# A change to a kernel

A Trainium2 kernel in raw Bass. Each change is traced through the code before it is run; then its result is given, and at the end why.

## The inputs

From the reference program:

~~~python
kernel_name = 'mk_gnn_resnorm_d4_gnn_r8_4a4dd9'
~~~

The reference program's inputs, by name, type and shape:

~~~text
x: float32 [6250, 128]
src: int32 [106250]
dst: int32 [106250]
edge_attr_64: float32 [106250, 64]
node_vec: float32 [6250]
L0_gnn_Wrel1: float32 [512, 128]
L0_gnn_brel1: float32 [512]
L0_gnn_Wroot1: float32 [512, 128]
L0_gnn_g1: float32 [512]
L0_gnn_b1: float32 [512]
L0_gnn_Wrel2: float32 [512, 512]
L0_gnn_brel2: float32 [512]
L0_gnn_Wroot2: float32 [512, 512]
L0_gnn_g2: float32 [512]
L0_gnn_b2: float32 [512]
L0_gnn_Wcls: float32 [128, 512]
L0_gnn_bcls: float32 [128]
L1_gnn_W1: float32 [128, 128]
L1_gnn_b1: float32 [128]
L1_gnn_W2: float32 [128, 128]
L3_gnn_Wl: float32 [128, 128]
L3_gnn_bl: float32 [128]
L3_gnn_Wr: float32 [128, 128]
L3_gnn_br: float32 [128]
L3_gnn_We: float32 [64, 128]
L3_gnn_att: float32 [4, 32]
L3_gnn_bias_out: float32 [128]
L3_gnn_gn_weight: float32 [128]
L3_gnn_gn_bias: float32 [128]
L3_gnn_gn_mean_scale: float32 [128]
~~~

## The kernel

This version passes the check below. Parts that the changes do not touch are left out, as marked.

~~~python
import concourse.bass as bass
from concourse import mybir
from contextlib import ExitStack
F32 = mybir.dt.float32
BF16 = mybir.dt.bfloat16
I32 = mybir.dt.int32
ALU = mybir.AluOpType
ACT = mybir.ActivationFunctionType
AX = mybir.AxisListType
N = 6250
E = 106250
F = 128
DH = 512
DE = 64
HEADS = 4
C = F // HEADS
FN = F + 1
FH = F + HEADS
P = 128
NT = -(-N // P)
NTP = NT + NT % 2
# ... lines 22 to 25 left out
U = 16
# ... lines 27 to 36 left out
BLK = TURNS3
HJ = HEADS * BLK
LEN = U3 * P
FX = F + 2 * HEADS + DE
# ... lines 41 to 45 left out
EPS = 1e-5
W = 2 * F + 1
def wait(eng, sem, value):
    if isinstance(value, int) and value <= 0:
        return
    eng.wait_ge(sem, value)
def turns(eng, body, n, last=0):
    body(0)
    with eng.Fori(1, n) as it:
        body(it)
class Memory:
    def __init__(self, nc, ctx):
        self.nc, self.ctx, self.sems = nc, ctx, []
# ... lines 59 to 63 left out
    def sb(self, name, shape, dt=F32):
        return self.ctx.enter_context(self.nc.sbuf_tensor(name, shape, dt))
    def bank(self, name):
        return self.ctx.enter_context(self.nc.psum_tensor(name, [P, 512], F32))
    def sem(self, name):
        self.sems.append(self.nc.alloc_semaphore(name))
        return self.sems[-1]
# ... lines 71 to 74 left out
def prepare(nc, g, a):
    with ExitStack() as ctx:
# ... lines 77 to 102 left out
        s_x = m.sem("s_x")
# ... lines 104 to 119 left out
        with nc.Block() as block:
            @block.gpsimd
            def _(p):
# ... lines 123 to 138 left out
                p.affine_select(out=g.ident[:, :], in_=g.ident[:, :], compare_op=ALU.not_equal, fill=1.0,
                                base=0, pattern=[[-1, P]], channel_multiplier=1).then_inc(s_init, 1)
# ... lines 141 to 216 left out
                def link(ins):
                    step(ins)
                    v.wait_ge(s_v, done)
# ... lines 220 to 263 left out
def max_pass(nc, g, tag, table, acc, clear=False):
    with ExitStack() as ctx:
# ... lines 266 to 285 left out
        s_go = m.sem(f"s_go{tag}")
# ... lines 287 to 304 left out
        with nc.Block() as block:
# ... lines 306 to 324 left out
                def body(it):
                    for h in range(2):
                        if not isinstance(it, int):
                            s.wait_ge(s_run, it * NG - NG + 2 * h + 2)
                        rows = g.d0flat[bass.ds(it * (U * P) + h * (U * P // 2), U * P // 2)]
                        s.dma_start(reset[:, h, :], rows.partition_broadcast(P)).then_inc(s_rst[h], 16)
                    if clear:
                        s.dma_start(g.M[bass.ds(it * P, P), 0:NT * P], zero[:, :]).then_inc(s_clear, 16)
# ... lines 333 to 384 left out
                def body(it):
                    for q in range(NG):
                        G = it * NG + q
                        for lag, stage in ((3, select), (1, transposed), (2, back)):
                            if not (isinstance(it, int) and q < lag):
                                stage(G - lag, (q - lag) % NG)
# ... lines 391 to 399 left out
            def _(v):
# ... lines 401 to 421 left out
                def add(G, q, k, T):
                    if k == 0:
                        wait(v, s_sel, G + 1)
                    wait(v, s_acc, G * GS + k)
                    to = acc[:, bass.ds(T[k] * P, P)]
                    v.tensor_tensor(to, to, sel[q % 2][:, k * P:(k + 1) * P], ALU.add).then_inc(s_acc, 1)
# ... lines 428 to 444 left out
                def step(it, q, last=0):
# ... lines 446 to 448 left out
                    at = lambda lag: (G - lag, (q - lag) % NG)
# ... lines 450 to 453 left out
                    if new:
# ... lines 455 to 457 left out
                        T = tiles_of(G, tregs)
# ... lines 459 to 470 left out
                    if new:
# ... lines 472 to 475 left out
                        v.tensor_tensor(nd[:, :], posd[:, :], poss, ALU.subtract).then_inc(s_c, 1)
# ... lines 477 to 488 left out
                    if new:
                        v.wait_ge(s_c, G * NCH + 3)
                        v.reciprocal(wn[:, :], dz[:, :]).then_inc(s_c, 1)
# ... lines 492 to 494 left out
                    if new:
                        v.wait_ge(s_c, G * NCH + 4)
                        v.scalar_tensor_tensor(out=w2[:, q % 2, :], in0=nd[:, :], scalar=0.0, in1=wn[:, :],
                                               op0=ALU.is_equal, op1=ALU.subtract).then_inc(s_c, 1)
                def body(it):
                    for q in range(NG):
                        step(it, q)
# ... lines 502 to 506 left out
        self.sem, self.names = sem, names
    def value(self, it, name, j):
        return it * (2 * len(self.names)) + 2 * self.names.index(name) + j + 1
    def wait(self, eng, it, name, j):
        eng.wait_ge(self.sem, self.value(it, name, j))
class Chain:
    def __init__(self, eng, sem, it, per):
        self.eng, self.sem, self.base, self.per, self.n = eng, sem, it * per, per, 0
    def link(self, ins):
        self.n += 1
        ins.then_inc(self.sem, 1)
        self.eng.wait_ge(self.sem, self.base + self.n)
    def end(self):
        assert self.n == self.per, (self.n, self.per)
def nodes_layernorm(v, ch, x, tmp, mean, var, s_root):
    ch.link(v.tensor_reduce(mean, x, AX.X, ALU.add))
    ch.link(v.tensor_scalar(mean, mean, 1.0 / F, None, ALU.mult))
    ch.link(v.tensor_tensor(x, x, bc_last(mean, F), ALU.subtract))
    ch.link(v.tensor_tensor(tmp, x, x, ALU.mult))
    ch.link(v.tensor_reduce(var, tmp, AX.X, ALU.add))
    ch.link(v.tensor_scalar(var, var, 1.0 / F, EPS, ALU.mult, ALU.add))
    ready = ch.n
    v.wait_ge(s_root, 1)
    ch.link(v.reciprocal(var, var))
    ch.link(v.tensor_tensor(x, x, bc_last(var, F), ALU.mult))
    return ready
def root_of_variance(block, ready, s, var, s_root):
    @block.scalar
    def _(e):
        e.wait_ge(s, ready)
        e.activation(var[:, :], var[:, :], ACT.Sqrt).then_inc(s_root, 1)
HALF_TILES = NTP // 2
HT = -(-ET // NTP)
def layer0(nc, g, a, tag, first, second):
    both = first and second
    with ExitStack() as ctx:
        m = Memory(nc, ctx)
        KD = DH // P
        sb = lambda name, shape: m.sb(name + tag, shape)
# ... lines 546 to 549 left out
        w12 = sb("w12", [P, 2, F])
        vec = {n: sb(n, [P, DH]) for n in ("brel1", "g1", "b1", "brel2", "g2", "b2")}
        vec.update({n: sb(n, [P, F]) for n in ("bcls", "L1b1")})
        xs, xT = sb("xs", [P, 2, F]), sb("xT", [P, 2, P])
        low, finite = sb("low", [P, 2, P]), sb("finite", [P, 2, P])
        agg = sb("agg", [P, 2, P])
        h = [sb(f"h{i}", [P, 2, DH]) for i in range(2)]
        hT = [sb(f"hT{i}", [P, 2, DH]) for i in range(2)]
# ... lines 558 to 564 stand in the diff
        big = [m.bank(f"big{tag}{j}") for j in range(2)]
        small = [m.bank(f"small{tag}{j}") for j in range(2)]
        s_w = m.sem("s_w" + tag)
        s_load = [m.sem(f"s_load{tag}{j}") for j in range(2)]
        s_store = [m.sem(f"s_store{tag}{j}") for j in range(2)]
        s_chain = m.sem("s_chain" + tag)
        if both:
            keyb = g.posb[:, 0:2 * (HT + 2) * P].rearrange("p (i w) -> p i w", i=2)
# ... lines 573 to 580 left out
        s_go = m.sem("s_go" + tag)
        pe_names, act_names, dve_names = [], [], []
        if first:
            pe_names += ["xT", "h1", "h1T"]
            act_names += ["xs", "xT", "root1", "h1T"] + ([] if both else ["hr"])
            dve_names += ["agg", "var1", "h1"]
        if second:
            pe_names += ["h2", "h2T", "cls", "yT", "x12"]
            act_names += ["root2", "h2T", "rooty", "yT", "x2"]
            dve_names += ([] if both else ["agg2"]) + ["var2", "h2", "vary", "y", "x12"]
        pe = Events(m.sem("s_pe" + tag), pe_names)
        act = Events(m.sem("s_act" + tag), act_names)
        dve = Events(m.sem("s_dve" + tag), dve_names)
        LINKS = 2 * ((2 + 6) * first + 2 * (second and not both) + (6 + 6 + 1) * second)
# ... lines 595 to 601 left out
        with nc.Block() as block:
            if both:
                @block.gpsimd
                def _(p):
                    def body(it):
                        for i in range(2):
                            p.wait_ge(s_cv, (it * 2 + i + 1) * 4)
                            p.sem_inc(s_go, 1)
                            for k in range(HT):
                                p.indirect_dma_start(out=g.M.rearrange("d s -> (d s)").unsqueeze(1),
                                                     out_offset=bass.IndirectOffsetOnAxis(ap=place[:, i, k:k + 1], axis=0),
                                                     in_=cnt[:, i, k:k + 1], in_offset=None).then_inc(s_put[i], 16)
                    turns(p, body, HALF_TILES)
            @block.sync
            def _(s):
                for to, of in loads:
                    s.dma_start(to, of).then_inc(s_w, 16)
                def body(it):
                    if both:
                        for i in range(2):
                            if not isinstance(it, int):
# ... lines 623 to 625 left out
                    for j in range(2):
                        T = it * 2 + j
                        if first and not both:
                            act.wait(s, it, "h1T", j)
                            s.dma_start(g.hT[bass.ds(T * P, P), :], hT[0][:, j, :]).then_inc(s_store[j], 16)
                            act.wait(s, it, "hr", j)
                            for q in range(KD):
                                s.dma_start(g.hq[q][bass.ds(T * P, P), 0:F], hr[:, j, q * F:(q + 1) * F]
                                            ).then_inc(s_store[j], 16)
                        if second:
                            if not both:
                                if not isinstance(it, int):
                                    pe.wait(s, it - 1, "h2", j)
                                s.dma_start(hT[0][:, j, :], g.hT[bass.ds(T * P, P), :]).then_inc(s_load[j], 16)
# ... lines 640 to 646 stand in the diff
                turns(s, body, HALF_TILES)
                if both:
# ... lines 649 to 656 stand in the diff
                    for j in range(2):
                        dve.wait(s, it, name, j)
                        s.activation(root[:, i, j:j + 1], mv[:, i, j, 1:2], ACT.Sqrt).then_inc(act.sem, 1)
                def body(it):
                    J = range(2)
                    if first:
                        for j in J:
                            s.activation(xs[:, j, :], g.xflat[:, bass.ds((it * 2 + j) * F, F)], ACT.Copy
                                         ).then_inc(act.sem, 1)
                        for j in J:
                            pe.wait(s, it, "xT", j)
                            s.activation(xT[:, j, :], tr[j][:, 0:P], ACT.Copy).then_inc(act.sem, 1)
                        roots(it, "var1", 0)
                        for j in J:
                            pe.wait(s, it, "h1T", j)
                            if not both and not isinstance(it, int):
                                s.wait_ge(s_store[j], it * (16 * (1 + KD)))
                            s.activation(hT[0][:, j, :], tr[j][:, :], ACT.Relu).then_inc(act.sem, 1)
                        if not both:
# ... lines 676 to 678 left out
                    if second:
                        roots(it, "var2", 1)
                        for j in J:
                            pe.wait(s, it, "h2T", j)
                            s.activation(hT[1][:, j, :], tr[j][:, :], ACT.Relu).then_inc(act.sem, 1)
                        roots(it, "vary", 2)
                        for j in J:
                            pe.wait(s, it, "yT", j)
# ... lines 687 to 695 stand in the diff
                t.wait_ge(s_w, 16 * len(loads))
                def body(it):
                    J = range(2)
                    later = not isinstance(it, int)
                    if first:
                        for j in J:
                            act.wait(t, it, "xs", j)
                            if later and not both:
# ... lines 704 to 716 left out
                    if second:
                        for j in J:
                            if both:
# ... lines 720 to 723 left out
                            for k in range(KD):
                                ins = t.matmul(big[j][:, :], hT[0][:, j, k * P:(k + 1) * P], wroot2[:, k, :],
                                               start=k == 0, stop=both and k == KD - 1)
                            if not both:
# ... lines 728 to 736 left out
                        for j in J:
                            act.wait(t, it, "h2T", j)
                            if later:
                                act.wait(t, it - 1, "x2", j)
# ... lines 741 to 753 left out
            def _(v):
                v.wait_ge(s_w, 16 * len(loads))
                def body(it):
# ... lines 757 to 759 left out
                    def count(n):
                        if not both:
                            return
                        for c in range(counted[0], counted[0] + n):
# ... lines 764 to 773 left out
                            if k == HT - 1:
# ... lines 775 to 777 left out
                                at = bass.ds((it * 2 + i) * HT, HT)
# ... lines 779 to 781 left out
                                v.tensor_tensor(move[:, :], move[:, :], g.other[:, at], ALU.bitwise_and).then_inc(s_cv, 1)
                                v.wait_ge(s_cv, (it * 2 + i) * 4 + 3)
                                v.tensor_tensor(place[:, i, :], g.place[:, at], move[:, :], ALU.bitwise_xor).then_inc(s_cv, 1)
                        counted[0] += n
                    def stats(j, i, x):
                        ch.link(v.bn_stats(st[:, i, j, :], x))
                        v.sem_inc(s_go, 1)
                        ch.link(v.bn_aggr(mv[:, i, j, :], st[:, i, j, :]))
                        v.tensor_scalar(mv[:, i, j, 1:2], mv[:, i, j, 1:2], EPS, None, ALU.add).then_inc(dve.sem, 1)
                    def norm(j, i, x, root_of):
                        act.wait(v, it, root_of, j)
                        ch.link(v.reciprocal(mv[:, i, j, 1:2], root[:, i, j:j + 1]))
                        ch.link(v.tensor_scalar(x, x, mv[:, i, j, 0:1], mv[:, i, j, 1:2], ALU.subtract, ALU.mult))
# ... lines 795 to 806 left out
                    if first:
                        for j in J:
                            part = g.accT[:, bass.ds((it * 2 + j) * P, P)]
# ... lines 810 to 812 left out
                            v.tensor_tensor(agg[:, j, :], finite[:, j, :], part, ALU.mult).then_inc(dve.sem, 1)
                        affine(0, "h1", ("brel1", "g1", "b1"), "root1")
                    if second:
# ... lines 816 to 837 left out
                        for j in J:
                            pe.wait(v, it, "x12", j)
                            to = g.yflat[:, bass.ds((it * 2 + j) * F, F)]
# ... lines 841 to 852 left out
            def _(v):
                v.memset(half[:, :, :], 0.5).then_inc(s_half, 1)
            @block.sync
            def _(s):
                s.wait_ge(s_half, 1)
                for q in range(DH // F):
                    s.dma_start(g.hq[q][:, F:2 * F].rearrange("(t p) f -> p t f", p=P), half[:, :, :]).then_inc(s_out, 16)
                    s.dma_start(g.hq[q][0:N, 2 * F:2 * F + 1], a["node_vec"].unsqueeze(1)).then_inc(s_out, 16)
                s.wait_ge(s_out, 32 * (DH // F))
# ... lines 862 to 866 left out
            def _(s):
                s.dma_start(g.agg2[q, :, :], g.accT).then_inc(s_k, 16)
                s.wait_ge(s_k, 16)
def all_have_equal(nc, g):
    CH = 512
# ... lines 872 to 897 left out
            def _(t):
                for c, (lo, n) in enumerate(chunks):
                    t.wait_ge(s_v, max(1, c))
                    t.matmul(shown[c % 2][:, 0:n], g.ones[:, :], high[:, lo:lo + n], start=True, stop=True
                             ).then_inc(s_t, 1)
def sum_pass(nc, g, tag, table, acc):
    with ExitStack() as ctx:
# ... lines 905 to 909 left out
        s_idx, s_go = m.sem(f"s_idx{tag}"), m.sem(f"s_go{tag}")
# ... lines 911 to 914 left out
        with nc.Block() as block:
# ... lines 916 to 947 left out
            def _(v):
# ... lines 949 to 955 left out
                def add(G, q):
                    v.load(regs, g.T[0:1, bass.ds(G * GS, GS)])
                    T = [v.snap(r, min_val=0, max_val=NT - 1) for r in regs]
                    wait(v, s_sel, G + 1)
                    for k in range(GS):
                        wait(v, s_acc, G * GS + k)
                        to = acc[:, bass.ds(T[k] * FN, FN)]
# ... lines 963 to 978 left out
def finish1(nc, g, tag):
    with ExitStack() as ctx:
        m = Memory(nc, ctx)
        mean, var = m.sb("mean1" + tag, [P, NTP]), m.sb("var1" + tag, [P, NTP])
        acc = g.acc[:, :].rearrange("p (t f) -> p t f", f=FN)
        s, s_root = m.sem("s_fin1" + tag), m.sem("s_root1" + tag)
# ... lines 985 to 987 left out
            def _(v):
                ch = Chain(v, s, 0, 0)
                ch.link(v.tensor_copy(g.deg[:, :], acc[:, :, F]))
                ch.link(v.tensor_tensor(g.y[:, :, :], g.y[:, :, :], bc_last(g.deg[:, :], F), ALU.mult))
                ch.link(v.tensor_tensor(g.xflat, g.xflat, g.yflat, ALU.add))
                ch.link(v.tensor_tensor(g.x[:, :, :], g.x[:, :, :], acc[:, :, 0:F], ALU.add))
                ready.append(nodes_layernorm(v, ch, g.x[:, :, :], g.y[:, :, :], mean[:, :], var[:, :], s_root))
            root_of_variance(block, ready[0], s, var, s_root)
CHAINS = 8
def scatter_pass(nc, g):
    HP = U * P // 2
    with ExitStack() as ctx:
# ... lines 1000 to 1008 left out
        before = m.sb("before2", [P, GS])
# ... lines 1010 to 1027 left out
        s_add = [m.sem(f"s_add2{i}") for i in range(CHAINS)]
        s_go = m.sem("s_go2")
        LK = 4
        with nc.Block() as block:
            @block.gpsimd
            def _(p):
# ... lines 1034 to 1036 left out
                p.affine_select(out=lower[:, :], in_=lower[:, :], compare_op=ALU.is_gt, fill=0.0,
                                base=0, pattern=[[-1, P]], channel_multiplier=1).then_inc(s_ini, 1)
# ... lines 1039 to 1058 left out
            def _(s):
# ... lines 1060 to 1062 left out
                def body(it):
                    for h in range(2):
                        if not isinstance(it, int):
                            s.wait_ge(s_same, it * NG - NG + 2 * h + 2)
                        at = bass.ds(it * (U * P) + h * HP, HP)
                        s.dma_start(dstb[:, h, :], g.drelflat[at].partition_broadcast(P)).then_inc(s_b[h], 16)
                        s.dma_start(srcb[:, h, :], g.srcflat[at].partition_broadcast(P)).then_inc(s_b[h], 16)
# ... lines 1070 to 1076 left out
                def body(it):
                    for q in range(NG):
                        G = it * NG + q
                        wait(s, s_v, G + 1)
                        wait(s, s_s, G - 1)
                        s.activation(val[:, q % 2, :], vps[q % 2][:, :], ACT.Copy).then_inc(s_vc, 1)
                        if not (isinstance(it, int) and q < 1):
                            sums(G - 1, (q - 1) % NG)
# ... lines 1085 to 1087 left out
            def _(t):
# ... lines 1089 to 1097 left out
                def body(it):
                    for q in range(NG):
                        G = it * NG + q
                        t.load(regs, g.T[0:1, bass.ds(G * GS, GS)])
                        T = [t.snap(r, min_val=0, max_val=NT - 1) for r in regs]
# ... lines 1103 to 1113 left out
            def _(v):
# ... lines 1115 to 1117 left out
                def body(it):
                    for q in range(NG):
# ... lines 1120 to 1141 left out
                        v.tensor_scalar(far[:, :], srcs, spare[:, :], -1.0, ALU.subtract, ALU.mult).then_inc(s_c, 1)
# ... lines 1143 to 1150 left out
def add_sums(nc, g):
    with ExitStack() as ctx:
        m = Memory(nc, ctx)
        part = [m.sb(f"part{i}", [P, NTP, F]) for i in range(2)]
        s, s_ld = m.sem("s_fin2g"), [m.sem(f"s_ld2{i}") for i in range(2)]
        with nc.Block() as block:
            @block.sync
            def _(y):
                for c in range(CHAINS):
                    wait(y, s, c - 1)
                    y.dma_start(part[c % 2][:, :, :], g.sums[c][0:NP, :].rearrange("(t p) f -> p t f", p=P)
                                ).then_inc(s_ld[c % 2], 16)
            @block.vector
            def _(v):
                ch = Chain(v, s, 0, 0)
                for c in range(CHAINS):
                    v.wait_ge(s_ld[c % 2], 16 * (c // 2 + 1))
                    ch.link(v.tensor_tensor(g.x[:, :, :], g.x[:, :, :], part[c % 2][:, :, :], ALU.add))
def dense_tables(nc, g, a):
    with ExitStack() as ctx:
# ... lines 1171 to 1182 left out
        first, after = m.sb("first_t", [P, KB]), m.sb("after_t", [P, KB])
# ... lines 1184 to 1188 left out
        s_ini, s_ld = m.sem("s_init_t"), m.sem("s_ldt")
# ... lines 1190 to 1192 left out
        with nc.Block() as block:
            @block.gpsimd
            def _(p):
# ... lines 1196 to 1200 left out
                p.iota(spare[:, :], [[P, KB * P]], base=0, channel_multiplier=1).then_inc(s_ini, 1)
                p.memset(g.earlier[:, :], EARLIER).then_inc(s_ini, 1)
                p.wait_ge(s_ini, 7)
                p.affine_select(out=g.earlier[:, :], in_=g.earlier[:, :], compare_op=ALU.is_gt, fill=1.0,
                                base=P, pattern=[[-1, 3 * P]], channel_multiplier=1).then_inc(s_ini, 1)
            @block.sync
            def _(s):
                s.wait_ge(s_ini, 4)
                for to, name in ((dst_i, "dst"), (src_i, "src")):
                    s.dma_start(to[:, 0:ET // P, :], a[name][0:full * P].rearrange("(b p e) -> p b e", p=P, e=P)).then_inc(s_ld, 16)
                    s.dma_start(to[0:EF - full, ET // P, :],
                                a[name][full * P:EF * P].rearrange("(p e) -> p e", e=P)).then_inc(s_ld, 16)
                    s.dma_start(to[EF - full:EF - full + 1, ET // P, 0:EREM], a[name][EF * P:E].unsqueeze(0)).then_inc(s_ld, 16)
                s.dma_start(next_i[:, 0:ET // P], a["dst"][P:(full + 1) * P].rearrange("(b p e) -> p b e", p=P, e=P)[:, :, 0]
                            ).then_inc(s_ld, 16)
                s.dma_start(next_i[0:EF - full - 1, ET // P:ET // P + 1],
                            a["dst"][(full + 1) * P:EF * P].rearrange("(p e) -> p e", e=P)[:, 0:1]).then_inc(s_ld, 16)
                s.dma_start(next_i[EF - full - 1:EF - full, ET // P:ET // P + 1],
                            a["dst"][EF * P:EF * P + 1].unsqueeze(0)).then_inc(s_ld, 16)
# ... lines 1220 to 1225 left out
            def _(t):
                t.wait_ge(s_v, 16)
                i = 0
                for b in range(KB):
                    for of in (key, src_f, dst_f):
                        wait(t, s_cp, i - 1)
                        t.transpose(tr[i % 2][:, 0:P], of[:, b, :], g.ident[:, :]).then_inc(s_tr, 1)
                        i += 1
                t.matmul(badp[:, 0:1], g.ones[:, :], bad[:, :], start=True, stop=True).then_inc(s_bad, 1)
            @block.vector
            def _(v):
                ch = Chain(v, s_v, 0, 0)
                v.wait_ge(s_ld, 16 * 9)
# ... lines 1239 to 1247 left out
                ch.link(v.tensor_scalar(pad[:, :, :], dst_f[:, :, :], float(N), None, ALU.is_ge))
                ch.link(v.scalar_tensor_tensor(out=key[:, :, :], in0=pad[:, :, :], scalar=float(1 << 23), in1=key[:, :, :],
                                               op0=ALU.mult, op1=ALU.add))
                ch.link(v.tensor_scalar(first[:, :], dst_f[:, :, 0], float(N), None, ALU.min))
                ch.link(v.tensor_tensor(whole[:, :], first[:, :], dst_f[:, :, P - 1], ALU.is_equal))
                ch.link(v.tensor_scalar(after[:, :], next_i[:, :], float(N), None, ALU.min))
                ch.link(v.tensor_tensor(wide[:, :], after[:, :], first[:, :], ALU.subtract))
# ... lines 1255 to 1258 left out
                assert ch.n == 16
                i = 0
                for b in range(KB):
                    for to in (g.keycol[:, b * P:(b + 1) * P], cols_i[:, 0, b * P:(b + 1) * P], cols_i[:, 1, b * P:(b + 1) * P]):
                        v.wait_ge(s_tr, i + 1)
                        v.tensor_copy(to, tr[i % 2][:, 0:P]).then_inc(s_cp, 1)
                        i += 1
                v.wait_ge(s_cp, i)
                ch.link(v.tensor_scalar(mask[:, :], cols_i[:, 1, :], NT * P, -1, ALU.is_ge, ALU.mult))
                ch.link(v.tensor_scalar(cols_i[:, 1, :], cols_i[:, 1, :], 13, None, ALU.arith_shift_left))
                ch.link(v.tensor_tensor(g.place[:, :], cols_i[:, 0, :], cols_i[:, 1, :], ALU.bitwise_or))
                ch.link(v.tensor_scalar(spare_row[:, :], spare_row[:, :], 13, None, ALU.arith_shift_left))
                ch.link(v.tensor_tensor(spare[:, :], spare[:, :], spare_row[:, :], ALU.bitwise_or))
                ch.link(v.tensor_tensor(g.other[:, :], g.place[:, :], spare[:, :], ALU.bitwise_xor))
                ch.link(v.tensor_tensor(mask[:, :], mask[:, :], g.other[:, :], ALU.bitwise_and))
                ch.link(v.tensor_tensor(g.place[:, :], g.place[:, :], mask[:, :], ALU.bitwise_xor))
# ... lines 1275 to 1280 stand in the diff
    PAIRS = CH // 2
    assert NT == WC * CH + 1 and CH == 2 * PAIRS
    with ExitStack() as ctx:
        m = Memory(nc, ctx)
        x3 = m.sb("x3d", [P, NT, 3, F], BF16)
        part = 7
        rest = m.sb("restd", [P, 2, part, F])
        mat = m.sb("matd", [P, 2, NT, WC * P], BF16)
        ps = [m.bank(f"psd{i}") for i in range(4)]
        s_x, s_ld, s_pe, s_add = m.sem("s_xd"), [m.sem(f"s_ldd{i}") for i in range(2)], m.sem("s_ped"), m.sem("s_addd")
        tmp = m.sb("tmpd", [P, 4, F])
        with nc.Block() as block:
            @block.sync
            def _(s):
                def load(c, b, w):
                    s.dma_start(mat[:, b, :, 0:w * P],
                                g.M[0:NT * P, bass.ds(c * (WC * P), w * P)].rearrange("(t p) s -> p t s", p=P)
                                ).then_inc(s_ld[b], 16)
                def body(it):
                    for b in range(2):
                        wait(s, s_pe, (it * 2 + b - 1) * WC)
                        load(it * 2 + b, b, WC)
                load(0, 0, WC)
                load(1, 1, WC)
                with s.Fori(1, PAIRS) as it:
                    for b in range(2):
                        s.wait_ge(s_pe, (it * 2 + b - 1) * WC)
                        load(it * 2 + b, b, WC)
                s.wait_ge(s_pe, (CH - 1) * WC)
                load(CH, 0, 1)
            @block.tensor
            def _(t):
                t.wait_ge(s_x, 4 * NT // part)
                def tile(S, b, k):
                    wait(t, s_add, S - 3)
                    for T in range(NT):
                        ins = t.matmul(ps[k][:, 0:3 * F], mat[:, b, T, k * P:(k + 1) * P],
                                       x3[:, T, :, :].rearrange("p i f -> p (i f)"), start=T == 0, stop=T == NT - 1)
                    ins.then_inc(s_pe, 1)
                def body(it):
                    for b in range(2):
                        t.wait_ge(s_ld[b], 16 * (it + 1))
                        for k in range(WC):
                            tile((it * 2 + b) * WC + k, b, k)
                turns(t, body, PAIRS)
                t.wait_ge(s_ld[0], 16 * (PAIRS + 1))
                tile(CH * WC, 0, 0)
            @block.vector
            def _(v):
                n = 0
                def link(ins):
                    nonlocal n
                    ins.then_inc(s_x, 1)
                    n += 1
                for c in range(NT // part):
                    at = slice(c * part, (c + 1) * part)
                    r = rest[:, c % 2, :, :]
                    link(v.tensor_copy(x3[:, at, 0, :], g.x[:, at, :]))
                    v.wait_ge(s_x, n)
                    link(v.tensor_tensor(r, g.x[:, at, :], x3[:, at, 0, :], ALU.subtract))
                    v.wait_ge(s_x, n)
                    link(v.tensor_copy(x3[:, at, 1, :], r))
                    v.wait_ge(s_x, n)
                    link(v.tensor_tensor(x3[:, at, 2, :], r, x3[:, at, 1, :], ALU.subtract))
                v.wait_ge(s_x, n)
                assert n == 4 * NT // part
                def add(S, k):
                    to = g.xflat[:, bass.ds(S * F, F)]
                    v.wait_ge(s_pe, S + 1)
                    v.tensor_tensor(tmp[:, k, :], to, ps[k][:, 0:F], ALU.add).then_inc(s_x, 1)
                    v.wait_ge(s_x, S * 2 + 4 * NT // part + 1)
                    v.tensor_tensor(tmp[:, k, :], tmp[:, k, :], ps[k][:, F:2 * F], ALU.add).then_inc(s_x, 1)
                    v.wait_ge(s_x, S * 2 + 4 * NT // part + 2)
                    v.tensor_tensor(to, tmp[:, k, :], ps[k][:, 2 * F:3 * F], ALU.add).then_inc(s_add, 1)
                def body(it):
                    for i in range(2 * WC):
                        add(it * (2 * WC) + i, i % WC)
                turns(v, body, PAIRS)
                add(CH * WC, 0)
def finish2(nc, g):
    with ExitStack() as ctx:
        m = Memory(nc, ctx)
        mean, var = m.sb("mean2", [P, NTP]), m.sb("var2", [P, NTP])
        tmp = m.sb("tmp2", [P, NTP, F])
        ready, s_root, s_fin = [], m.sem("s_root2"), m.sem("s_fin2")
        with nc.Block() as block:
            @block.vector
            def _(v):
                ch = Chain(v, s_fin, 0, 0)
                ready.append(nodes_layernorm(v, ch, g.x[:, :, :], tmp[:, :, :], mean[:, :], var[:, :], s_root))
            root_of_variance(block, ready[0], s_fin, var, s_root)
def layer3_nodes(nc, g, a):
    with ExitStack() as ctx:
# ... lines 1374 to 1378 left out
        xr, rest = m.sb("xr3w", [P, 2, F]), m.sb("rest3", [P, 2, F])
# ... lines 1380 to 1382 left out
        s_store = [m.sem(f"s_store3{j}") for j in range(2)]
        pe = Events(m.sem("s_pe3"), ["xT", "lr"])
        act = Events(m.sem("s_act3"), ["xs", "xT"])
        dve = Events(m.sem("s_dve3"), ["xl", "xr", "hi", "rest", "mid", "lo"])
        with nc.Block() as block:
            @block.sync
            def _(s):
# ... lines 1390 to 1392 left out
                def body(it):
                    for j in range(2):
                        dve.wait(s, it, "xl", j)
                        s.dma_start(g.xl_rows[bass.ds((it * 2 + j) * P, P), :], xl[:, j, :]).then_inc(s_store[j], 16)
                    for j in range(2):
                        dve.wait(s, it, "xr", j)
                        s.dma_start(g.xr_rows[bass.ds((it * 2 + j) * P, P), :], xr[:, j, :]).then_inc(s_store[j], 16)
                turns(s, body, HALF_TILES)
                for j in range(2):
                    s.wait_ge(s_store[j], 32 * HALF_TILES)
            @block.scalar
            def _(s):
                def body(it):
                    for j in range(2):
                        if not isinstance(it, int):
                            pe.wait(s, it - 1, "xT", j)
                        s.activation(xs[:, j, :], g.xflat[:, bass.ds((it * 2 + j) * F, F)], ACT.Copy).then_inc(act.sem, 1)
                    for j in range(2):
                        pe.wait(s, it, "xT", j)
                        s.activation(xT[:, j, :], tr[j][:, 0:P], ACT.Copy).then_inc(act.sem, 1)
                turns(s, body, HALF_TILES)
# ... lines 1414 to 1428 left out
            def _(v):
                v.wait_ge(s_w, 64)
                def part(it, j, i):
# ... lines 1432 to 1454 left out
def score_pass(nc, g, a):
    HP = 2 * GS * P
    with ExitStack() as ctx:
# ... lines 1458 to 1481 left out
        s_go = m.sem("s_go3")
# ... lines 1483 to 1485 left out
        with nc.Block() as block:
# ... lines 1487 to 1549 left out
            def _(t):
                regs = [t.alloc_register(f"v3{j}") for j in range(GS)]
                def body(it):
                    for q in range(NG3):
                        G, c, b = it * NG3 + q, q % NG, q % 2
                        t.load(regs, g.T[0:1, bass.ds(G * GS, GS)])
                        T = [t.snap(r, min_val=0, max_val=NT - 1) for r in regs]
# ... lines 1557 to 1568 left out
            def _(v):
# ... lines 1570 to 1574 left out
                def heads(it, q):
                    G = it * NG3 + q
                    wait(v, s_w, G + 1)
                    to = g.score[:, :].rearrange("p (c h j) -> p c h j", h=HEADS, j=BLK)[:, GS * q:GS * (q + 1), :, bass.ds(it, 1)]
# ... lines 1579 to 1606 left out
                def body(it):
                    for q in range(NG3):
                        step(it, q)
                turns(v, body, TURNS3)
                step(TURNS3, 0, False)
def segment_weights(nc, g):
    with ExitStack() as ctx:
# ... lines 1614 to 1616 left out
        S = m.sb("S6", [HJ, LEN])
# ... lines 1618 to 1627 left out
        small = m.bank("small6")
# ... lines 1629 to 1637 left out
        with nc.Block() as block:
            @block.vector
            def _(v):
# ... lines 1641 to 1680 left out
                for b in range(Q):
                    part = slice(b * 4 * P, (b + 1) * 4 * P)
# ... lines 1683 to 1691 left out
            def _(s):
                for h in range(HEADS):
                    s.dma_start(reset[h * BLK:(h + 1) * BLK, 0:LEN],
                                g.d0row[0:SPX, :].rearrange("(j c) e -> j (c e)", c=U3)).then_inc(s_rst, 16)
# ... lines 1696 to 1734 left out
def self_loops(nc, g, a):
    with ExitStack() as ctx:
# ... lines 1737 to 1745 left out
        s_c, s_x, s_e = m.sem("s_cl"), m.sem("s_xln"), m.sem("s_el")
        pe = Events(m.sem("s_pel"), ["lT", "z"])
        act = Events(m.sem("s_actl"), ["ls", "lT", "z"])
        LINKS = 13
        s_go = m.sem("s_gol")
        acc = g.out[:, :].rearrange("p (t f) -> p t f", f=FX)
        with nc.Block() as block:
            @block.sync
            def _(s):
                s.dma_start(xl[:, :, :], g.xl_rows.rearrange("(t p) f -> p t f", p=P)).then_inc(s_x, 16)
                s.dma_start(xr[:, :, :], g.xr_rows.rearrange("(t p) f -> p t f", p=P)).then_inc(s_x, 16)
# ... lines 1757 to 1786 left out
            def _(v):
                ch = Chain(v, s_c, 0, 0)
                deg = g.deg[:, :]
# ... lines 1790 to 1809 left out
def weighted_pass(nc, g, a):
    with ExitStack() as ctx:
# ... lines 1812 to 1827 left out
        with nc.Block() as block:
            @block.sync
            def _(s):
                def body(it):
                    for q in range(NG3):
                        G, c = it * NG3 + q, q % NG
                        wait(s, s_val, G - NG + 1)
                        s.dma_start(rows[:, c, :].rearrange("p (k f) -> p k f", k=GS),
                                    g.rows[bass.ds(G * GS, GS), :, :].rearrange("k e f -> e k f")).then_inc(s_r[c], 16)
                turns(s, body, TURNS3)
# ... lines 1838 to 1879 left out
            def _(v):
# ... lines 1881 to 1883 left out
                def add(G, q):
                    v.load(regs, g.T[0:1, bass.ds(G * GS, GS)])
                    T = [v.snap(r, min_val=0, max_val=NT - 1) for r in regs]
                    wait(v, s_o, G + 1)
                    for k in range(GS):
                        wait(v, s_out, G * GS + k)
                        to = g.out[:, bass.ds(T[k] * FX, FX)]
                        v.tensor_tensor(to, to, ops[q % 2][k // 2][:, (k % 2) * FX:(k % 2 + 1) * FX], ALU.add
                                        ).then_inc(s_out, 1)
                def body(it):
                    for q in range(NG3):
                        G, c = it * NG3 + q, q % NG
                        wait(v, s_o, G - NG + 1)
                        v.tensor_tensor(hot[:, c, :, :], bc_mid(g.iota_n[:, :], GS),
                                        bc_last(g.drel[:, bass.ds(G * GS, GS)], P), ALU.is_equal).then_inc(s_hot, 1)
                        if not (isinstance(it, int) and q < 2):
                            add(G - 2, (q - 2) % NG)
# ... lines 1901 to 1903 left out
def finish3(nc, g, a):
    with ExitStack() as ctx:
# ... lines 1906 to 1916 left out
        s, s_w, s_root, s_sum, s_groot = m.sem("s5"), m.sem("s_w5"), m.sem("s_root5"), m.sem("s_sum5"), m.sem("s_gr5")
        ready = []
        with nc.Block() as block:
            @block.sync
            def _(e):
                e.dma_start(xl[:, :, :], g.xl_rows.rearrange("(t p) f -> p t f", p=P)).then_inc(s_w, 16)
                for n in names:
                    e.dma_start(vec[n][:, :], a["L3_gnn_" + n].partition_broadcast(P)).then_inc(s_w, 16)
            @block.vector
            def _(v):
# ... lines 1927 to 1929 left out
                acc = g.out[:, :].rearrange("p (t f) -> p t f", f=FX)
# ... lines 1931 to 1965 left out
            def _(t):
                for i, (bank, rows) in enumerate(((mp, out[:, :]), (vp, sqf))):
                    t.wait_ge(s, ready[i])
                    for T in range(NT):
                        w = g.valid if T == NT - 1 else g.ones
                        ins = t.matmul(bank[:, 0:F], w[:, :], rows[:, T * F:(T + 1) * F], start=T == 0, stop=T == NT - 1)
                    ins.then_inc(s_sum, 1)
            @block.scalar
            def _(e):
                e.wait_ge(s, ready[2])
                e.activation(scale[:, :], scale[:, :], ACT.Sqrt).then_inc(s_groot, 1)
                e.wait_ge(s, ready[3])
                e.activation(var[:, :], var[:, :], ACT.Sqrt).then_inc(s_root, 1)
# ... lines 1979 to 1986 left out
            def _(s):
                s.dma_start(g.We[:, :], a["L3_gnn_We"][:, :]).then_inc(s_w, 16)
                s.dma_start(g.att[:, :], a["L3_gnn_att"].rearrange("h c -> (h c)").partition_broadcast(P)).then_inc(s_w, 16)
                s.wait_ge(s_w, 32)
# ... lines 1991 to 2007 left out
def build(nc, a, out):
# ... lines 2009 to 2021 left out
    g.x2 = dram("x2", (NP, F))
    g.sums = [dram(f"sums{c}", (NP + P, F)) for c in range(CHAINS)]
    g.M = dram("edge_counts", (TURNS * P, PITCH), BF16)
# ... lines 2025 to 2028 left out
    with ExitStack() as ctx:
        ctx.enter_context(nc.allow_non_contiguous_dma(reason="columns of positions and node tiles, a few thousand words"))
# ... lines 2031 to 2034 left out
        g.T = m.sb("T", [1, SPX], I32)
# ... lines 2036 to 2042 left out
        g.deg = m.sb("deg", [P, NTP])
        g.x = m.sb("x_nodes", [P, NTP, F])
        g.xflat = g.x[:, :, :].rearrange("p t f -> p (t f)")
        with ExitStack() as c12:
            m12 = Memory(nc, c12)
            g.acc = m12.sb("acc", [P, NTP * FN])
            g.accT = g.acc[:, 0:NP]
            g.y = m12.sb("y_nodes", [P, NTP, F])
            g.yflat = g.y[:, :, :].rearrange("p t f -> p (t f)")
            with ExitStack() as c0:
                m0 = Memory(nc, c0)
# ... lines 2054 to 2057 left out
                with ExitStack() as cp:
                    g.posb = Memory(nc, cp).sb("posb", [P, NP])
                    prepare(nc, g, a)
                    dense_tables(nc, g, a)
                    max_pass(nc, g, "a", g.xp[0:N, :], g.accT, True)
                    all_have_equal(nc, g)
                    lack = nc.values_load(g.lack[0:1, 0:1], min_val=0, max_val=N + 2 * KB * P)
                    with nc.If(lack > 0):
# ... lines 2066 to 2068 left out
                        for q in range(DH // F):
                            max_pass(nc, g, f"q{q}", g.hq[q][0:N, :], g.accT)
                            keep_agg2(nc, g, q)
                        layer0(nc, g, a, "s", False, True)
                        sum_pass(nc, g, "1g", g.x2[0:N, :], g.acc[:, :])
                        finish1(nc, g, "g")
                        scatter_pass(nc, g)
                        add_sums(nc, g)
# ... lines 2077 to 2084 stand in the diff
        store(nc, g, out)
def store(nc, g, out):
    with ExitStack() as ctx:
        s_o = Memory(nc, ctx).sem("s_stored")
        with nc.Block() as block:
            @block.sync
            def _(s):
                s.dma_start(out[0:(NT - 1) * P, :].rearrange("(t p) f -> p t f", p=P), g.x[:, 0:NT - 1, :]).then_inc(s_o, 16)
                s.dma_start(out[(NT - 1) * P:N, :], g.x[0:N - (NT - 1) * P, NT - 1, :]).then_inc(s_o, 16)
                s.wait_ge(s_o, 32)
def kernel(**inputs):
# ... lines 2096 to 2102 left out
    for name, v in inputs.items():
        v = np.asarray(v)
        if name in transposed:
            v, name = v.T, transposed[name]
# ... lines 2107 to 2117 left out
    out = nc.dram_tensor("out", (N, F), F32, kind="ExternalOutput").ap()
# ... lines 2119 to 2121 left out
~~~

## The check

Each version is built for the chip and then run in the instruction-level simulator with its race detector on. The run must end, and the outputs must be finite and agree with the reference within bounds. A version can fail by a data race, a semaphore race, a deadlock, NaN or inf, wrong values, a read of memory that it has not written, or a refusal by the build. The simulator fills memory that was never written with NaN and refuses most reads of bytes that still belong to an earlier tile. The race detector takes semaphore waits and drains, with what follows from them, as order. Queue order serves between TensorE's matmuls and transposes, except in the row-tile case below; on another engine it does not order a compute instruction's write after an earlier compute instruction's read, whatever the distance. It also counts as data races, when nothing orders them, two engines on one PSUM bank and 32-partition quadrant, reads included; two matmuls from different row tiles of one tiling mode into one bank and quadrant; and two Pool instructions in which different Q7 cores both read or both write the same 16 partitions, the cores being counted from each operand's start partition. A wait on an engine's compute instruction covers its earlier compute instructions. Most reads of SBUF or PSUM bytes last written under another tensor's name are refused, padding included.

## Change 1, to the kernel above

~~~diff
--- before.py
+++ after.py
@@ -558,7 +558,7 @@
         hr = sb("hr", [P, 2, DH])
         agg2, low2 = sb("agg2", [P, 2, DH]), sb("low2", [P, 2, DH])
         y, yT = sb("y", [P, 2, F]), sb("yT", [P, 2, P])
-        x2 = sb("x2", [P, 2, F])
+        x2 = None if both else sb("x2", [P, 2, F])
         st, mv = sb("st", [P, 3, 2, 6]), sb("mv", [P, 3, 2, 2])
         root = sb("root", [P, 3, 2])
         tr = [m.bank(f"tr{tag}{j}") for j in range(2)]
@@ -640,7 +640,7 @@
                                 s.dma_start(agg2[:, j, :].rearrange("p (q n) -> p q n", q=KD),
                                             g.agg2[:, :, bass.ds(T * P, P)].rearrange("q p n -> p q n")
                                             ).then_inc(s_load[j], 16)
-                    if second:
+                    if second and not both:
                         for j in range(2):
                             act.wait(s, it, "x2", j)
                             s.dma_start(g.x2[bass.ds((it * 2 + j) * P, P), :], x2[:, j, :]).then_inc(s_store[j], 16)
@@ -649,8 +649,9 @@
                     for i in range(2):
                         s.wait_ge(s_put[i], 16 * HT * HALF_TILES)
                 per = 16 * HALF_TILES * (1 if second else 1 + KD)
-                for j in range(2):
-                    s.wait_ge(s_store[j], per)
+                if not both:
+                    for j in range(2):
+                        s.wait_ge(s_store[j], per)
             @block.scalar
             def _(s):
                 def roots(it, name, i):
@@ -687,9 +688,13 @@
                             s.activation(yT[:, j, :], tr[j][:, 0:P], ACT.Copy).then_inc(act.sem, 1)
                         for j in J:
                             dve.wait(s, it, "x12", j)
-                            if not isinstance(it, int):
-                                s.wait_ge(s_store[j], it * 16)
-                            s.activation(x2[:, j, :], small[j][:, F:2 * F], ACT.Copy).then_inc(act.sem, 1)
+                            if both:
+                                to = g.accT[:, bass.ds((it * 2 + j) * P, P)]
+                            else:
+                                to = x2[:, j, :]
+                                if not isinstance(it, int):
+                                    s.wait_ge(s_store[j], it * 16)
+                            s.activation(to, small[j][:, F:2 * F], ACT.Copy).then_inc(act.sem, 1)
                 turns(s, body, HALF_TILES)
             @block.tensor
             def _(t):
@@ -1275,6 +1280,120 @@
                 ch.link(v.tensor_tensor(g.other[:, :], g.place[:, :], spare[:, :], ALU.bitwise_xor))
                 v.wait_ge(s_bad, 1)
                 v.tensor_copy(g.bad[:, :], badp[:, 0:1])
+def dense_sum(nc, g):
+    WC = 2
+    CH = NT // WC
+    PAIRS = CH // 2
+    assert NT == WC * CH + 1 and CH == 2 * PAIRS
+    BANKS = 2 * WC
+    with ExitStack() as ctx:
+        m = Memory(nc, ctx)
+        x2 = g.acc[:, 0:NT * F].rearrange("p (t f) -> p t f", f=F)
+        x3 = m.sb("x3s", [P, NT, 3 * F + 2], BF16)
+        part = 7
+        rest = m.sb("rests", [P, 2, part, F])
+        mat = m.sb("mats", [P, 2, NT, WC * P], BF16)
+        tmp = m.sb("tmp_ds", [P, BANKS, F])
+        st, mv = m.sb("st_ds", [P, BANKS, 6]), m.sb("mv_ds", [P, BANKS, 2])
+        root = m.sb("root_ds", [P, BANKS])
+        ps = [m.bank(f"pss{i}") for i in range(BANKS)]
+        s_ld = [m.sem(f"s_lds{i}") for i in range(2)]
+        s_x, s_pe, s_add = m.sem("s_x_ds"), m.sem("s_pe_ds"), m.sem("s_add_ds")
+        s_var, s_root, s_chain = m.sem("s_var_ds"), m.sem("s_root_ds"), m.sem("s_chain_ds")
+        SPLIT = 4 * NT // part + 1
+        with nc.Block() as block:
+            @block.sync
+            def _(s):
+                for c in range(CH + 1):
+                    w = min(WC, NT - c * WC)
+                    wait(s, s_pe, (c - 1) * WC)
+                    s.dma_start(mat[:, c % 2, :, 0:w * P], g.M[c * WC * P:(c * WC + w) * P, 0:NT * P], transpose=True
+                                ).then_inc(s_ld[c % 2], 16)
+            @block.tensor
+            def _(t):
+                t.wait_ge(s_x, SPLIT)
+                def tile(S, b, k):
+                    wait(t, s_add, S - BANKS + 1)
+                    for T in range(NT):
+                        ins = t.matmul(ps[b * WC + k][:, 0:3 * F + 1], mat[:, b, T, k * P:(k + 1) * P],
+                                       x3[:, T, 0:3 * F + 1], start=T == 0, stop=T == NT - 1)
+                    ins.then_inc(s_pe, 1)
+                def body(it):
+                    for b in range(2):
+                        t.wait_ge(s_ld[b], 16 * (it + 1))
+                        for k in range(WC):
+                            tile((it * 2 + b) * WC + k, b, k)
+                turns(t, body, PAIRS)
+                t.wait_ge(s_ld[0], 16 * (PAIRS + 1))
+                tile(CH * WC, 0, 0)
+            @block.scalar
+            def _(e):
+                def one(S, i):
+                    e.wait_ge(s_var, S + 1)
+                    e.activation(root[:, i:i + 1], mv[:, i, 1:2], ACT.Sqrt).then_inc(s_root, 1)
+                def body(it):
+                    for i in range(BANKS):
+                        one(it * BANKS + i, i)
+                turns(e, body, PAIRS)
+                one(PAIRS * BANKS, 0)
+            @block.vector
+            def _(v):
+                n = 0
+                def link(ins):
+                    nonlocal n
+                    ins.then_inc(s_x, 1)
+                    n += 1
+                link(v.memset(x3[:, :, 3 * F:3 * F + 1], 1.0))
+                for c in range(NT // part):
+                    at = slice(c * part, (c + 1) * part)
+                    r = rest[:, c % 2, :, :]
+                    hi, mid, lo = (x3[:, at, i * F:(i + 1) * F] for i in range(3))
+                    link(v.tensor_copy(hi, x2[:, at, :]))
+                    v.wait_ge(s_x, n)
+                    link(v.tensor_tensor(r, x2[:, at, :], hi, ALU.subtract))
+                    v.wait_ge(s_x, n)
+                    link(v.tensor_copy(mid, r))
+                    v.wait_ge(s_x, n)
+                    link(v.tensor_tensor(lo, r, mid, ALU.subtract))
+                v.wait_ge(s_x, n)
+                assert n == SPLIT
+                LINKS = 8
+                def add(ch, S, i):
+                    to, of = g.xflat[:, bass.ds(S * F, F)], g.yflat[:, bass.ds(S * F, F)]
+                    v.wait_ge(s_pe, S + 1)
+                    v.tensor_copy(g.deg[:, bass.ds(S, 1)], ps[i][:, 3 * F:3 * F + 1]).then_inc(s_chain, 1)
+                    ch.n += 1
+                    ch.link(v.tensor_tensor(tmp[:, i, :], to, ps[i][:, 0:F], ALU.add))
+                    ch.link(v.tensor_tensor(tmp[:, i, :], tmp[:, i, :], ps[i][:, F:2 * F], ALU.add))
+                    v.tensor_tensor(tmp[:, i, :], tmp[:, i, :], ps[i][:, 2 * F:3 * F], ALU.add).then_inc(s_add, 1)
+                    v.wait_ge(s_add, S + 1)
+                    ch.link(v.scalar_tensor_tensor(out=to, in0=of, scalar=g.deg[:, bass.ds(S, 1)], in1=tmp[:, i, :],
+                                                   op0=ALU.mult, op1=ALU.add))
+                    ch.link(v.bn_stats(st[:, i, :], to))
+                    ch.link(v.bn_aggr(mv[:, i, :], st[:, i, :]))
+                    v.tensor_scalar(mv[:, i, 1:2], mv[:, i, 1:2], EPS, None, ALU.add).then_inc(s_var, 1)
+                def norm(ch, S, i):
+                    to = g.xflat[:, bass.ds(S * F, F)]
+                    v.wait_ge(s_root, S + 1)
+                    ch.link(v.reciprocal(mv[:, i, 1:2], root[:, i:i + 1]))
+                    ch.link(v.tensor_scalar(to, to, mv[:, i, 0:1], mv[:, i, 1:2], ALU.subtract, ALU.mult))
+                def body(it):
+                    ch = Chain(v, s_chain, it, BANKS * LINKS)
+                    if isinstance(it, int):
+                        ch.base, ch.n = -2, 2
+                    else:
+                        ch.base = it * (BANKS * LINKS) - 2
+                    for i in range(BANKS):
+                        S = it * BANKS + i
+                        if i or not isinstance(it, int):
+                            norm(ch, S - 1, (i - 1) % BANKS)
+                        add(ch, S, i)
+                turns(v, body, PAIRS)
+                ch = Chain(v, s_chain, 0, 0)
+                ch.base = PAIRS * BANKS * LINKS - 2
+                norm(ch, CH * WC - 1, BANKS - 1)
+                add(ch, CH * WC, 0)
+                norm(ch, CH * WC, 0)
 def dense_pass(nc, g):
     WC = 4
     CH = NT // WC
@@ -2077,8 +2196,9 @@
                     with nc.Else():
                         nc.all_engine_barrier()
                         layer0(nc, g, a, "b", True, True)
-                        sum_pass(nc, g, "1", g.x2[0:N, :], g.acc[:, :])
-                        finish1(nc, g, "")
+                        cp.close()
+                        c0.close()
+                        dense_sum(nc, g)
         dense_pass(nc, g)
         finish2(nc, g)
         layer3(nc, g, a)
~~~

### Trace

1. The diff, hunk by hunk.
- Hunk 1: `x2` in `layer0` becomes `None` when `both`.
- Hunk 2: the sync store of `x2` to DRAM `g.x2` runs only when `not both`.
- Hunk 3: the final `s_store` waits run only when `not both`.
- Hunk 4: with `both`, the ScalarE copy of `small[j][:, F:2 * F]` goes to `g.accT`, tile `it*2+j`.
- Hunk 5: new `dense_sum`, with `x3s`, `rests`, `mats`, `tmp_ds`, `st_ds`, `mv_ds`, `root_ds`, four banks `pss0..3` and eight semaphores. It writes `g.deg` and `g.xflat`.
- Hunk 6: the Else branch closes `cp` and `c0`, then calls `dense_sum` in place of `sum_pass` and `finish1`.

2. Constants. N=6250 gives NT=49 and NTP = 49+1 = 50. `HALF_TILES` is 25. In `dense_sum`, WC=2, CH=24, PAIRS=12 and BANKS=4, so both asserts hold (49=2*24+1, 24=2*12).

3. Hunks 1 to 3: is a wait lost that something else needed? The removed store took `act "x2"` and fed `s_store`. The ScalarE wait on `s_store` in the `x2` part moves into the `not both` arm, and the one before `hT[0]` already has `if not both`. No DRAM store remains to wait for, so no printed waiter is orphaned. The `"x2"` event is still incremented once per j, so the `Events` numbering is unchanged.

4. Hunk 4: can ScalarE overwrite an `accT` tile before VectorE has read it? `part = g.accT[:, bass.ds((it * 2 + j) * P, P)]` is read by the op that increments `dve.sem` for `"agg"`. ScalarE first runs `dve.wait(s, it, "x12", j)`, a later event on the same VectorE semaphore. Trip 0 writes tiles 0 and 1, trip 12 tiles 24 and 25, and trip 24 tiles 48 and 49. No later trip reads an earlier tile as `part`. ScalarE may read PSUM and write SBUF. Closed by the `"x12"` wait.

5. `dense_sum` input: `x2 = g.acc[:, 0:NT*F]` is 6272 columns under the name `g.acc`, all written by layer0 tiles 0..48. Pad rows 6250..6271 enter `x3` too. Their counts sit in `M` columns of nodes that do not exist, and `max_pass` with `clear` zeroes 0:NT*P. Lines that set the pad inputs are left out.

6. Orientation: `g.place` is built as `cols_i[:, 0]` (source) or'ed with `cols_i[:, 1]` (destination) shifted by 13, so `M[d, s]`. The transposed load gives `mat[p, t, j] = M[c*256+j, t*128+p]`. The matmul then sums over sources for each destination, which is what `sum_pass` did. Column 384 of `x3` is 1.0, so output column 384 is the in-degree.

7. Is the transposed DMA legal? It is issued from sync, moves BF16, writes SBUF and has row counts 256 or 128. The Trainium skill's DMA page asks for HWDGE, a 2-byte dtype, a multiple of 16 and 32-byte alignment. `x3s` is 49*386*2 = 37828 bytes, which is 4 past a multiple of 32, so the alignment of `mats` depends on the allocator's padding, which no printed line shows. How the builder takes the 3-D destination is not shown either. All transposes are on one stream. This stays a risk, not a finding.

8. `s_ld` and `s_pe`: chunk c waits `s_pe >= (c-1)*2`. For c=2 that is 2, the end of chunk 0, which used buffer 0. For c=24 it is 46, the end of chunk 22. TensorE waits 16*(it+1), ending with 16*13=208 on `s_ld[0]`, which receives chunks 0,2,..,24, thirteen of them. The counts agree.

9. PSUM: tile S uses bank S%4 and waits `s_add >= S-3`. S=4 waits 1, S=48 waits 45. The increment follows the third add of that bank, and the `g.deg` copy and earlier adds precede it on waits. The output is 385 fp32 columns, under 512. No bank conflict.

10. `s_chain`: each `add` gives 6 increments and each `norm` 2. Trip 0 starts with base -2 and n 2. Its four adds and three norms give 30. Trip 1 has base 30 and adds 32. After 12 trips the total is 30+11*32=382, and the tail base is 12*32-2=382. The waits match. The `deg` copy has no immediate wait, but the next `link` waits for both increments. `tmp` is covered by `v.wait_ge(s_add, S + 1)`.

11. `mv` and `root`: `reciprocal` overwrites `mv[:, i, 1:2]` after `s_root >= S+1`, so ScalarE has read it. ScalarE rewrites `root[:, i]` at S+4 only after `s_var >= S+5`, which VectorE signals after the linked norm of S. Ordered.

12. Space: the new large tensors are 37828 + 7168 + 50176 + 2048 bytes, about 97 KB. `g.x`, `g.acc` and `g.y` add about 77 KB, and `c0` and `cp` are closed. The later `dense_pass` mat alone is 100352 bytes. The full total cannot be formed from printed lines, but nothing points to the limit.

13. What did the removed `finish1` write that is read later? It ran `ch.link(v.tensor_copy(g.deg[:, :], acc[:, :, F]))`, all 50 columns of `g.deg = m.sb("deg", [P, NTP])`. The new code writes `g.deg[:, bass.ds(S, 1)]`. S runs 0..3 in trip 0, 24..27 in trip 6, 44..47 in trip 11, then `CH * WC` = 48. Column 49 is never written by `dense_sum`.

14. Does a later reader reach column 49? In `self_loops`, `deg = g.deg[:, :]` takes all 50 columns. Its neighbours also span `NP` rows: `xl_rows` is read as `(t p) f`, and `layer3_nodes` writes it for 25 pairs, 50 tiles. No slice to NT is printed on `deg`. `finish1` in the If branch is not on the path taken. The exact consuming op is left out, as are initialisations in `prepare`; no printed line writes `g.deg` column 49 before that.

15. `g.x` tile 49 is skipped too, but layer0 reads it as `xs` for tile 49, so it holds earlier data. `finish2` over all NTP tiles therefore meets written bytes. That one is closed.

16. Weighing: synchronisation, PSUM use and arithmetic of `dense_sum` close. The one fault in printed lines is column 49 of `g.deg`, written in full before and now only for 49 tiles, while `self_loops` takes the full width. It would be met on every schedule as a read of memory never written (NaN fill). The transposed DMA form is a lesser risk of build refusal. The forecast is an unwritten read, tempered by the left-out lines.

Verdict before the run: it reads memory that it has not written, or goes out of bounds (chance of passing: 36 in 100).

### Result

The version read memory that it had not written, or went out of bounds.

~~~text
RuntimeError: Attempt to read data for sbuf tensor deg (id: 17) accessed memory that's partially uninitialized
~~~

## Trying a fix

Steps 13 and 14 found it: the message's tensor `deg` is `g.deg`, [P, NTP] with 50 columns, and "partially uninitialized" fits column 49, which `dense_sum` leaves unwritten. Zeroing that column there, counted in `SPLIT`, restores the full width.

~~~diff
--- before.py
+++ after.py
@@ -1301,5 +1301,5 @@
         s_x, s_pe, s_add = m.sem("s_x_ds"), m.sem("s_pe_ds"), m.sem("s_add_ds")
         s_var, s_root, s_chain = m.sem("s_var_ds"), m.sem("s_root_ds"), m.sem("s_chain_ds")
-        SPLIT = 4 * NT // part + 1
+        SPLIT = 4 * NT // part + 2
         with nc.Block() as block:
             @block.sync
@@ -1345,4 +1345,5 @@
                     n += 1
                 link(v.memset(x3[:, :, 3 * F:3 * F + 1], 1.0))
+                link(v.memset(g.deg[:, NT:NTP], 0.0))
                 for c in range(NT // part):
                     at = slice(c * part, (c + 1) * part)
~~~

The memset writes column 49 and the loop writes columns 0 to 48, so all 50 hold data. `n` and `SPLIT` both become 30, and VectorE waits for that count, so no race follows. No memory is added. The remaining risk is that tile 49 of `g.x` no longer passes `finish1`, and that left-out lines of later passes need more of it; the pad degree 0 is likely harmless. Passing is expected. Chance of passing: 87 in 100.

The patched version passed the check.

The pass confirms that column 49 of `g.deg` was the unwritten part and that 30 increments satisfy both `assert n == SPLIT` and the TensorE wait; the patched version was not run on a chip. The patch cures the fault by writing the missing column, and gives up no part of the change. The pass does not show what the left-out lines do with a pad degree of 0, beyond outputs that agree with the reference.

## Why change 1 failed

The deciding rule, that bytes never written may as a rule not be read, is a stated rule of the check. Before the change, the full-width copy in `finish1` protected these lines on the path taken.

On a chip (not run) the missing column would hold stale bytes. It belongs to tile 49, while `store` writes tiles 0 to 48 and `finish3` sums `range(NT)`. Whether stale values could reach an output through the left-out lines is unclear.

The trace in hindsight. The forecast was right. Step 13 decided it by comparing the width of the removed copy with the range of S; step 14 found the likely reader. The `s_chain` total of 382, the `s_pe` wait of 46, the thirteen loads on `s_ld[0]` and the 37828 bytes of `x3s` recount the same.

Step 14 rests partly on left-out lines, since the op that uses `deg` is not printed. Steps 7 and 12 left the transposed load and the space open. The message from the first run is a read at run time, so the build had accepted the load and the space, and the patched version passes with both unchanged. Step 15's closing of `g.x` tile 49 is borne out as well: the patched `dense_sum` still does not write that tile.

To carry over. When a whole-tensor write is replaced by a per-tile loop, compare the loop's tile range with the padded width that later readers take. Here NT = 49 columns were written, while the tensor and its printed full-width view have NTP = 50.
